# A change to a kernel

A Trainium2 kernel in raw Bass. Each change is traced through the code before it is run; then its result is given, and at the end why.

## The inputs

The reference program's inputs, by name, type and shape:

~~~text
x: float32 [3125, 128]
src: int32 [100000]
dst: int32 [100000]
edge_attr_64: float32 [100000, 64]
L0_gnn_W_self1: float32 [128, 128]
L0_gnn_W_neigh1: float32 [128, 128]
L0_gnn_b1: float32 [128]
L0_gnn_W_self2: float32 [128, 128]
L0_gnn_W_neigh2: float32 [128, 128]
L0_gnn_b2: float32 [128]
L1_gnn_W1: float32 [320, 128]
L1_gnn_b1: float32 [128]
L1_gnn_W2: float32 [128, 128]
L1_gnn_b2: float32 [128]
L1_gnn_Wn: float32 [128, 128]
L1_gnn_bn: float32 [128]
L1_gnn_gamma: float32 [128]
L1_gnn_beta: float32 [128]
L2_gnn_W: float32 [128, 128]
L2_gnn_b: float32 [128]
L2_gnn_gamma: float32 [128]
L2_gnn_beta: float32 [128]
L3_gnn_W: float32 [128, 128]
L3_gnn_b: float32 [128]
L3_gnn_gamma: float32 [128]
L3_gnn_beta: float32 [128]
L3_gnn_gin_eps: float32 [1]
~~~

## The kernel

This version passes the check below. Parts that the changes do not touch are left out, as marked.

~~~python
from contextlib import ExitStack
import concourse.bass as bass
from concourse import mybir
F32 = mybir.dt.float32
BF16 = mybir.dt.bfloat16
I32 = mybir.dt.int32
I16 = mybir.dt.int16
ALU = mybir.AluOpType
ACT = mybir.ActivationFunctionType
P = 128
N = 3125
E = 100000
D = 128
# ... lines 14 to 27 left out
CHUNKS = [(c, min(CH, NT - c)) for c in range(0, NT, CH)]
NFULL = NT // CH
PAIRS = NFULL // 2
NC = len(CHUNKS)
# ... lines 32 to 34 left out
SEG = 8
SEG0 = 9
ROUNDS = 7
RB = NB // ROUNDS
FB = RB // 2
RI = RB // 4
LAG = 2
APART = FB - 1
LATE = J * (NB + 1) + J * NB
assert NT * WIN_A <= 512 and GRP % 2 == 0 and NB == 4 * RI * ROUNDS and ROUNDS - LAG == EARLY
# ... lines 45 to 49 left out
def build(nc, t, out, x1_d, xa_d, xb_d, table_d, late_d):
    ctx = ExitStack()
    with ctx:
# ... lines 53 to 85 left out
        parts = [arena[:, 1600 * q:1600 * (q + 1)].bitcast(BF16).rearrange("p (k d) -> p k d", d=D)
                 for q in range(3)]
        xn = arena[:, 4800:8000].rearrange("p (k d) -> p k d", d=D)
# ... lines 89 to 142 left out
        res = [arena[:, a:a + 512].rearrange("p (j d) -> p j d", d=D) for a in (8000, 8512)]
# ... lines 144 to 148 left out
        res3 = res + [third(src_idx).bitcast(F32)]
# ... lines 150 to 192 left out
        hi_ready = sem("hi_ready")
        res_ready = sem("res_ready")
        mid_ready = sem("mid_ready")
        low_ready = sem("low_ready")
# ... lines 197 to 289 left out
        def blocks(eng, iteration):
            with eng.Fori(1, SEG0) as i:
                iteration(i)
            for c in range(EARLY):
                i0 = SEG0 + SEG * c
                iteration(i0, c, 0)
                iteration(i0 + 1, c, 1)
                with eng.Fori(i0 + 2, min(i0 + SEG, NB // SLOTS - 1)) as i:
                    iteration(i, c, 2, i - (i0 + 2))
# ... lines 299 to 326 left out
        def scan(eng, s, tile, before=None, after=None):
# ... lines 328 to 345 left out
        def _(sp):
# ... lines 347 to 377 left out
            load_nodes(xn, t["x"], loads[3])
# ... lines 379 to 413 left out
            sp.wait_ge(res_ready, 2 * NC)
            with sp.If_ne(flag, 0):
                scan(sp, H, scan_tile, before=store_table(xn, 1))
            load_nodes(xn, t["x"], loads[3])
# ... lines 418 to 420 left out
            sp.dma_start(x1_d[:, :].rearrange("(k p) d -> p k d", p=P), xn).then_inc(loads[5], 16)
# ... lines 422 to 451 left out
                sp.dma_start(up_x1[c], x1_d[k0 * P:(k0 + nt) * P, :].rearrange("(k p) d -> p k d", p=P)
                             ).then_inc(x1_loaded[0], 16)
            def edge_loads(i, v, b, last=False):
                if not (isinstance(i, int) and i == 0 and v < 2):
                    features(i, v, last)
                passed(sp, z_ready, i, v, back=2)
                sp.dma_start(w_e[v % 2][R:KE, :], xb_d[bass.ds(b, WIN), :]).then_inc(w_loaded[v], 16)
            with sp.If_ne(flag, 0):
                for_update()
                scan(sp, MLP, scan_tile)
            with sp.Else():
                for v in range(SLOTS):
                    edge_loads(0, v, first_bases[v])
                for_update()
                sp.dma_start(w_b[:, :], bcast(t["L1_gnn_bn"])).then_inc(bn_loaded, 16)
                x1_rows(0)
                def iteration(i, c=None, r=None, u=None):
                    b = bases(sp, base_regs, i)
                    for v in range(SLOTS):
                        edge_loads(i, v, b[v])
                    if r == 1:
                        sp.wait_ge(xb_ready, c + 1)
                        x1_rows(c + 1)
                blocks(sp, iteration)
                b = bases(sp, base_regs, NB // SLOTS - 1)
                for v in range(SLOTS):
                    edge_loads(NB // SLOTS - 1, v, b[v], last=(v == SLOTS - 1))
            phase_end(sp, 6)
            with sp.If_ne(flag, 0):
                sp.dma_start(bias_b[:, :], bcast(t["L1_gnn_bn"])).then_inc(bn_loaded, 16)
                for c, (k0, nt) in enumerate(CHUNKS):
                    sp.dma_start(x1[c], x1_d[k0 * P:(k0 + nt) * P, :].rearrange("(k p) d -> p k d", p=P)
                                 ).then_inc(x1_loaded[c > 0], 16)
                sp.dma_start(w_b[:, :], t["L2_gnn_W"]).then_inc(loads[7], 16)
            with sp.Else():
                x1_rows(NC - 1)
                sp.wait_ge(lin_ready, 3 * NC)
                sp.dma_start(w_b[:, :], t["L2_gnn_W"]).then_inc(loads[7], 16)
            sp.wait_ge(low_ready, 3 * NC)
            sp.dma_start(bias_b[:, :], bcast(t["L2_gnn_b"])).then_inc(loads[8], 16)
            sp.dma_start(gamma_b[:, :], bcast(t["L2_gnn_gamma"])).then_inc(loads[8], 16)
            sp.dma_start(beta_b[:, :], bcast(t["L2_gnn_beta"])).then_inc(loads[8], 16)
            def store_scaled():
                sp.wait_ge(gx_ready, 1)
                store_table(g_x, 2)()
            with sp.If_ne(flag, 0):
                scan(sp, X2, scan_tile, before=store_scaled)
            phase_end(sp, 7)
            sp.dma_start(w_b[:, :], t["L3_gnn_W"]).then_inc(loads[9], 16)
            sp.dma_start(cols[:, 0:1], col(t["L3_gnn_b"])).then_inc(loads[9], 16)
            sp.dma_start(cols[:, 1:2], col(t["L3_gnn_gamma"])).then_inc(loads[9], 16)
            sp.dma_start(cols[:, 2:3], col(t["L3_gnn_beta"])).then_inc(loads[9], 16)
            sp.dma_start(cols[:, 3:4], bcast(t["L3_gnn_gin_eps"])).then_inc(loads[9], 16)
            with sp.If_ne(flag, 0):
                scan(sp, X3, scan_tile, before=store_table(xn, 3))
            phase_end(sp, 8)
            for g, (k0, nt) in enumerate(PAIR):
                sp.wait_ge(out_ready, g + 1)
                if nt == 2 * CH:
                    sp.dma_start(out[k0 * P:(k0 + nt) * P, :].rearrange("(k p) d -> p k d", p=P),
                                 xn[:, k0:k0 + nt, :]).then_inc(out_stored, 16)
                else:
                    sp.dma_start(out[k0 * P:N, :], xn[0:TAIL, k0, :]).then_inc(out_stored, 16)
            sp.wait_ge(out_stored, 16 * len(PAIR))
        @block.gpsimd
        def _(pool):
            g = Count(pool, g_own)
            g.add(pool.memset(xn[:, NT - 1, :], 0.0))
            g.add(pool.memset(ident_f[:, :], 0.0))
            g.add(pool.memset(ident_h[:, :], 0.0))
            g.wait()
            g.add(pool.affine_select(out=ident_f[:, :], in_=ident_f[:, :], compare_op=ALU.not_equal, fill=1.0,
                                     base=0, pattern=[[-1, P]], channel_multiplier=1))
            g.add(pool.affine_select(out=ident_h[:, :], in_=ident_h[:, :], compare_op=ALU.not_equal, fill=1.0,
                                     base=0, pattern=[[-1, P]], channel_multiplier=1))
            g.add(pool.iota(iota_c, pattern=[[1, NT * WIN_A]], base=0, channel_multiplier=0))
            g.add(pool.iota(win_i[:, :], pattern=[[1, WIN]], base=0, channel_multiplier=0,
                            allow_small_or_imprecise_dtypes=True))
            g.add(pool.memset(ones_h[:, :], 1.0))
            g.add(pool.iota(iota_j, pattern=[[1, P], [0, J]], base=0, channel_multiplier=0,
# ... lines 532 to 554 stand in the diff
                if s == ONES:
                    return
                pool.sem_inc(gather_mark, 1)
                table = {X: t["x"], MLP: xa_d[:, :]}.get(s, table_d[:, :])
                pool.indirect_dma_start(out=g_rows[0:n, :], out_offset=None, in_=table,
                                        in_offset=bass.IndirectOffsetOnAxis(ap=g_src[0:n, 0:1], axis=0)
                                        ).then_inc(rows_gathered[s], 16)
                if s == MLP:
                    pool.indirect_dma_start(out=g_rows_b[0:n, :], out_offset=None, in_=xb_d[:, :],
                                            in_offset=bass.IndirectOffsetOnAxis(ap=g_dst[0:n, 0:1], axis=0)
                                            ).then_inc(rows_gathered[s], 16)
            def node_iota():
                g.add(pool.iota(g_iota, pattern=[[1, NP]], base=0, channel_multiplier=0,
                                allow_small_or_imprecise_dtypes=True))
            flag = is_general(pool)
            with pool.If_ne(flag, 0):
                for n in (1, 2):
                    if n == 1:
                        node_iota()
                    scan_end(pool, n)
                scan(pool, X, scan_tile)
            phase_end(pool, 3)
            with pool.If_ne(flag, 0):
                scan(pool, H, scan_tile)
            phase_end(pool, 4)
            pool.drain().then_inc(phase_ends, 1)
            for u in range(2):
                pool.wait_ge(stored[0][u], 16 * len(stores(0, u)))
            def gather(i, v):
                passed(pool, idx_ready, i, v)
                passed(pool, z_ready, i, v, back=SLOTS)
                pool.sem_inc(gather_mark, 1)
                for j in range(J):
                    pool.indirect_dma_start(out=z_e[v][:, j * D:(j + 1) * D], out_offset=None, in_=xa_d[:, :],
                                            in_offset=bass.IndirectOffsetOnAxis(ap=idx[:, v, j:j + 1], axis=0)
                                            ).then_inc(g_loaded[v], 16)
            with pool.If_ne(flag, 0):
                scan(pool, MLP, scan_tile)
            with pool.Else():
                for v in range(SLOTS):
                    gather(0, v)
                with pool.Fori(1, NB // SLOTS) as i:
                    for v in range(SLOTS):
                        gather(i, v)
            phase_end(pool, 6)
            with pool.If_ne(flag, 0):
                pool.wait_ge(update_loaded, 48)
                for c, (k0, nt) in enumerate(CHUNKS):
                    x1_wait(pool, c)
                    pool.wait_ge(lin_used, 2 * NC + c + 1)
                    pool.tensor_tensor(x1[c], x1[c], over(beta_b, nt), ALU.add).then_inc(xb_ready, 1)
                scan(pool, X2, scan_tile)
            phase_end(pool, 7)
            with pool.If_ne(flag, 0):
                scan(pool, X3, scan_tile)
            phase_end(pool, 8)
        @block.tensor
        def _(pe):
            pe.wait_ge(prep_ready, 1)
            pe.wait_ge(g_own, 9)
            n = 0
            for half in range(2):
                for a, v in enumerate((p_comb, p_lo, p_drel, p_src)):
                    if n >= 2:
                        pe.wait_ge(prep_out, n - 1)
                    for j in range(J):
                        c0 = 512 * half + j * P
                        last = pe.transpose(ps[:, n % 2, GRP * j:GRP * (j + 1)], v[0:GRP, c0:c0 + P],
                                            ident_f[0:GRP, 0:GRP])
                    last.then_inc(prep_t, 1)
                    n += 1
            phase_end(pe, 1)
            a_regs = [pe.alloc_register(f"pe_a{q}") for q in range(8)]
            base_regs = a_regs[:SLOTS]
            def counts(i, q, b, all_before=False):
                v, h, bank = unit(q), q % 4 // 2, q % 4
                if h == 0:
                    pe.wait_ge(oh_ready, 4 * i + v + 1)
                for j in (2 * h, 2 * h + 1):
                    last = pe.matmul(ps[:, bank, 0:NT * WIN_A], oh_src[v][:, :, j], oh_dst[v][:, j, :],
# ... lines 635 to 640 left out
            def c1_sum(c, terms):
                k0, nt = CHUNKS[c]
                bank = c1_banks(c)[2]
                for k, p in terms:
                    if (k, p) == (0, 0) and c > 0:
                        pe.wait_ge(c1_sum_out, c)
                    if c == 0 and p == 0 and k % CH == 0:
                        pe.wait_ge(low_ready, k // CH + 1)
                    last = pe.matmul(ps[:, bank, 0:nt * P], parts[p][:, k, :], adj[:, k, k0 * P:(k0 + nt) * P],
# ... lines 650 to 652 left out
            def c1_own(c, j):
# ... lines 654 to 656 left out
                for p in range(3):
                    last = pe.matmul(ps[:, c1_banks(c)[0], j * P:(j + 1) * P], parts[p][:, CH * c + j, :], ident_h[:, :],
# ... lines 659 to 681 left out
            for r in range(LAG):
                b = a_bases(pe, a_regs, RI * r)
                for q in range(8):
                    counts(RI * r, q, b[q], all_before=(r > 0 and q == 0))
                with pe.Fori(RI * r + 1, RI * (r + 1)) as i:
# ... lines 687 to 690 left out
            for r in range(LAG, ROUNDS):
                c = r - LAG
                for n in range(RI):
                    i = RI * r + n
                    b = a_bases(pe, a_regs, i)
                    done = 12 * n
                    for q in range(8):
                        counts(i, q, b[q], all_before=((n, q) == (0, 0)))
                        if n < RI - 1:
# ... lines 700 to 703 left out
                        elif q == 0:
                            c1_sum(c, ALL_TERMS[done:])
                        elif q < 5:
                            c1_own(c, q - 1)
                        if n == RI - 1 and q >= 4:
# ... lines 709 to 724 left out
            def scan_tile(s, i, n, first, last):
# ... lines 726 to 739 left out
                elif s != ONES:
# ... lines 741 to 749 left out
            def summed(call, i, u, c0, nt):
                w = nt * P
                b = sum_bank(call, 2 * i + u) if isinstance(i, int) else u
                pe.wait_ge(low_ready, (call + 1) * NC)
# ... lines 754 to 756 left out
            def aggregate(call, i, u, c0, nt):
                w = nt * P
                wait_from_one(pe, agg_out, call * NC + 2 * i)
                for k in range(NT):
                    if u == 0 and k % CH == 0:
                        pe.wait_ge(low_ready, call * NC + k // CH + 1)
                    for q in range(3):
                        last = pe.matmul(ps[:, u, 0:w], parts[q][:, k, :], adj[:, k, bass.ds(c0, w)],
                                         start=(k == 0 and q == 0), stop=(k == NT - 1 and q == 2))
                last.then_inc(agg_ready, 1)
            def own_t(call, c, nt):
                wait_from_one(pe, self_out, call * NC + c)
                for j in range(nt):
                    for q in range(3):
                        last = pe.matmul(ps[:, 2, j * P:(j + 1) * P],
                                         parts[q][:, bass.ds(CH * c + j, 1), :].rearrange("p a d -> p (a d)"),
# ... lines 773 to 822 left out
            def x1_transposed(n, k0, nt):
                if n >= 2:
                    pe.wait_ge(proj_ts, n - 1)
                for j in range(nt):
                    last = pe.transpose(ps[:, n % 2, j * P:(j + 1) * P], xn[:, k0 + j, :], ident_f[:, :])
# ... lines 828 to 897 left out
            def partial(c, u, third):
                w = P if isinstance(u, int) and u == NC - 1 else CH * P
                if third == 0:
                    pe.wait_ge(low_ready, 2 * NC + c + 1)
# ... lines 902 to 952 left out
            def gcn_sums(u):
# ... lines 954 to 957 left out
                for c, j in src:
                    if u == 0 and j == 0:
                        pe.wait_ge(low_ready, 2 * NC + c + 1)
# ... lines 961 to 999 left out
            for g, (k0, nt) in enumerate(PAIR):
# ... lines 1001 to 1003 left out
                for j in range(nt):
                    k = k0 + j
                    o = ps[:, 2 * (g % 2) + j // CH, (j % CH) * D:(j % CH + 1) * D]
                    for q in range(3):
                        pe.matmul(o, ident_h[:, :], parts[q][:, k, :], start=(q == 0), stop=False)
# ... lines 1009 to 1011 left out
        def _(act):
# ... lines 1013 to 1032 left out
            def x_hi(c):
                k0, nt = CHUNKS[c]
                act.activation(parts[0][:, k0:k0 + nt, :], xn[:, k0:k0 + nt, :], ACT.Copy).then_inc(hi_ready, 1)
            def x_mid(c):
                k0, nt = CHUNKS[c]
                act.wait_ge(res_ready, c + 1)
                act.activation(parts[1][:, k0:k0 + nt, :], res[c % 2][:, 0:nt, :], ACT.Copy).then_inc(mid_ready, 1)
# ... lines 1040 to 1046 left out
            def c1_relu(c):
                k0, nt = CHUNKS[c]
                act.wait_ge(c1_done, c + 1)
                act.activation(xn[:, k0:k0 + nt, :], xn[:, k0:k0 + nt, :], ACT.Relu)
# ... lines 1051 to 1061 left out
            with act.Fori(NC + 1, RI * LAG) as i:
                written(i)
            for r in range(LAG, ROUNDS):
                c = r - LAG
                with act.Fori(RI * r, RI * r + 4) as i:
# ... lines 1067 to 1069 left out
                with act.Fori(RI * r + 4, RI * (r + 1) - 1) as i:
                    written(i)
                i = RI * (r + 1) - 1
# ... lines 1073 to 1089 left out
            def split(call, scale=None):
                for c, (k0, nt) in enumerate(CHUNKS):
                    if scale is None:
                        act.activation(parts[0][:, k0:k0 + nt, :], xn[:, k0:k0 + nt, :], ACT.Copy).then_inc(hi_ready, 1)
                    else:
                        for k in range(k0, k0 + nt):
                            last = act.activation(parts[0][:, k, :], xn[:, k, :], ACT.Copy, scale=scale[:, k:k + 1])
                        last.then_inc(hi_ready, 1)
                for c, (k0, nt) in enumerate(CHUNKS):
                    act.wait_ge(res_ready, call * NC + c + 1)
                    act.activation(parts[1][:, k0:k0 + nt, :], res[c % 2][:, 0:nt, :], ACT.Copy).then_inc(mid_ready, 1)
# ... lines 1101 to 1126 left out
            def relu_pair(c, k0, nt):
                if c % 2 or c == NC - 1:
# ... lines 1129 to 1131 left out
                    act.activation(xn[:, p0:p0 + pt, :], node[:, 0:pt, :], ACT.Relu).then_inc(relu_done, 1)
# ... lines 1133 to 1189 left out
            def up_norm_2(c):
                k0, nt = CHUNKS[c]
                norm_factors()
                for j in range(nt):
                    act.activation(xn[:, k0 + j, :], up_node[c][:, j, :], ACT.Identity,
# ... lines 1195 to 1201 left out
                act.activation(up_parts[c][0], up_node[c], ACT.Copy).then_inc(hi_ready, 1)
            def up_mid(c):
                act.wait_ge(res_ready, 2 * NC + c + 1)
                act.activation(up_parts[c][1], up_node[c], ACT.Copy).then_inc(mid_ready, 1)
# ... lines 1206 to 1239 left out
            def norm_2(c):
                k0, nt = CHUNKS[c]
                norm_factors()
                if c >= 3:
                    act.wait_ge(low_ready, 2 * NC + c - 2)
                for j in range(nt):
                    act.activation(res3[c % 3][:, j, :], node3[c % 3][:, j, :], ACT.Identity,
                                   scale=scaled[:, j:j + 1], bias=scaled[:, CH + j:CH + j + 1])
                    last = act.activation(xn[:, k0 + j, :], node3[c % 3][:, j, :], ACT.Identity,
# ... lines 1249 to 1251 left out
                act.activation(parts[0][:, k0:k0 + nt, :], res3[c % 3][:, 0:nt, :], ACT.Copy).then_inc(hi_ready, 1)
            def mid(c):
                k0, nt = CHUNKS[c]
                act.wait_ge(res_ready, 2 * NC + c + 1)
                act.activation(parts[1][:, k0:k0 + nt, :], res3[c % 3][:, 0:nt, :], ACT.Copy).then_inc(mid_ready, 1)
# ... lines 1257 to 1309 left out
                               bias=cols[:, 6:7], scale=cols[:, 5:6]).then_inc(bn_relu, 1)
            for k0, nt in PAIR:
                root(nt)
        @block.vector
        def _(dve):
            own = Count(dve, v_own)
            dve.memset(cols[:, 7:8], EPS)
            dve.memset(cols[:, 6:7], 0.0).then_inc(zero_ready, 1)
            own.add(dve.memset(off[:, :], 0.0))
            dve.wait_ge(loads[0], 48)
            own.add(dve.tensor_scalar(hi_i[0:GRP, :], raw_src[0:GRP, :], 7, None, ALU.arith_shift_right))
            own.add(dve.tensor_scalar(lo_i[0:GRP, :], raw_src[0:GRP, :], P - 1, None, ALU.bitwise_and))
            own.add(dve.tensor_copy(p_src[0:GRP, :], raw_src[0:GRP, :]))
            dve.wait_ge(loads[1], 48)
            for half in range(2):
                h = slice(512 * half, 512 * half + 512)
                own.add(dve.tensor_scalar(p_drel[0:GRP, h], raw_dst[0:GRP, h],
                                        raw_dst[0:GRP, 512 * half:512 * half + 1], None, ALU.subtract))
            own.wait()
            for h in range(4):
                own.add(dve.tensor_scalar(p_rel[0:GRP, SUB * h:SUB * (h + 1)], raw_dst[0:GRP, SUB * h:SUB * (h + 1)],
                                        raw_dst[0:GRP, SUB * h:SUB * h + 1], None, ALU.subtract))
            firsts = raw_dst[0:GRP, :].rearrange("p (b h e) -> p b h e", h=2, e=SUB)[:, :, :, 0]
            for c, x, y in ((4, 1, 0), (6, 0, 1)):
                own.add(dve.tensor_tensor(off[0:GRP, c:c + 2], firsts[:, :, x], firsts[:, :, y], ALU.subtract))
            own.add(dve.tensor_copy(p_lo[0:GRP, :], lo_i[0:GRP, :]))
            own.wait()
            dve.scalar_tensor_tensor(out=p_comb[0:GRP, :], in0=hi_i[0:GRP, :], scalar=float(WIN_A),
                                     in1=p_rel[0:GRP, :], op0=ALU.mult, op1=ALU.add).then_inc(prep_ready, 1)
            own.add(dve.tensor_reduce(off[0:GRP, 1:2], p_rel[0:GRP, :], mybir.AxisListType.X, ALU.max))
            own.add(dve.tensor_reduce(off[0:GRP, 2:3], p_rel[0:GRP, :], mybir.AxisListType.X, ALU.min))
            own.add(dve.tensor_scalar(off[0:GRP, 4:6], off[0:GRP, 4:6], float(WIN - WIN_A), None, ALU.subtract))
            own.wait()
            own.add(dve.tensor_scalar(off[0:GRP, 1:2], off[0:GRP, 1:2], WIN_A - 1.0, None, ALU.subtract))
            own.add(dve.tensor_scalar(off[0:GRP, 2:3], off[0:GRP, 2:3], -1.0, None, ALU.mult))
            dve.wait_ge(loads[2], 112)
            own.add(dve.tensor_tensor(falls, base_row[:, 0:NB - 1], base_row[:, 1:NB], ALU.subtract))
            own.add(dve.tensor_tensor(nears, base_row[:, 0:NB - APART], base_row[:, APART:NB], ALU.subtract))
            own.wait()
            own.add(dve.tensor_reduce(off[0:1, 8:9], falls, mybir.AxisListType.X, ALU.max))
            own.add(dve.tensor_reduce(off[0:1, 9:10], nears, mybir.AxisListType.X, ALU.max))
            own.wait()
            own.add(dve.tensor_scalar(off[0:1, 9:10], off[0:1, 9:10], float(WIN + WIN_A), None, ALU.add))
            for c in range(EARLY):
                for o, b in ((10, settled(c) + 1), (10 + EARLY, RB * (c + LAG))):
                    own.add(dve.tensor_scalar(off[0:1, o + c:o + c + 1], base_row[0:1, b:b + 1], -1.0,
                                              float(CH * P * (c + 1)), ALU.mult, ALU.add))
            dve.memset(words(0, 3), 0)
            dve.wait_ge(prep_t, 8)
            own.wait()
            dve.memset(words(20, 22), 0)
            dve.wait_ge(prep_out, 8)
            dve.memset(src_words[:, NB, :], 0)
            for a in (comb, drel_words):
                dve.memset(a[:, NB - 1, 0:DUP // P], -1.0)
                last = dve.memset(a[0:DUP % P, NB - 1, DUP // P:DUP // P + 1], -1.0)
            last.then_inc(prep_ready, 1)
            phase_end(dve, 1)
            def onehots(i, v, r):
                s = unit_block(i, v, r)
                dve.wait_ge(oh_used, 4 * i + v + 1)
                dve.tensor_tensor(oh_src[v], iota_j, lo_h[:, bass.ds(s, 1), :].broadcast_to([P, P, J]), ALU.is_equal)
                for j in range(J):
                    last = dve.tensor_scalar(oh_dst[v][:, j, :], iota_c, comb[:, bass.ds(s, 1), j], None, ALU.is_equal)
                last.then_inc(oh_ready, 1)
            def c1_combine(c):
                k0, nt = CHUNKS[c]
                o, w, _ = c1_banks(c)
                rows = xn[:, k0:k0 + nt, :]
                dve.wait_ge(c1_deg, c + 1)
                own.add(dve.tensor_scalar(inv_deg[:, k0:k0 + nt], ps[:, 7, k0:k0 + nt], 1.0, None, ALU.max))
                own.wait()
                own.add(dve.reciprocal(inv_deg[:, k0:k0 + nt], inv_deg[:, k0:k0 + nt]))
                dve.wait_ge(low_ready, NC)
                dve.wait_ge(c1_lin, c + 1)
                own.add(dve.tensor_tensor(rows, ps[:, w, 0:nt * D].rearrange("p (j d) -> p j d", d=D),
                                          bias_b[:, :].rearrange("p (a d) -> p a d", a=1).broadcast_to([P, nt, D]), ALU.add))
                own.wait()
                for j in range(nt):
                    last = dve.scalar_tensor_tensor(out=rows[:, j, :], in0=ps[:, o, j * D:(j + 1) * D],
# ... lines 1390 to 1402 stand in the diff
                    built(r, RI * r + 3, RI * (r + 1))
            dve.wait_ge(c1_deg, NC)
            own.add(dve.tensor_reduce(off[:, 3:4], ps[:, 7, 0:NT], mybir.AxisListType.X, ALU.max))
            own.wait()
            own.add(dve.tensor_scalar(off[:, 3:4], off[:, 3:4], 255.0, None, ALU.subtract))
            own.wait()
            dve.tensor_reduce(off[:, 0:1], off[:, 1:10 + 2 * EARLY], mybir.AxisListType.X, ALU.max).then_inc(off_ready, 1)
            c1_combine(EARLY - 1)
            dve.tensor_scalar(dinv[:, :], ps[:, 7, 0:NT], 1.0, None, ALU.add).then_inc(deg_ready, 1)
            dve.wait_ge(off_t, 1)
            own.add(dve.tensor_reduce(off[0:1, 3:4], ps[0:1, 3, 0:P], mybir.AxisListType.X, ALU.max))
            own.wait()
            dve.tensor_scalar(general[:, :], off[0:1, 3:4], 0.0, None, ALU.is_gt).then_inc(general_ready, 1)
            dve.wait_ge(deg_ready, 2)
            dve.reciprocal(dinv[:, :], std_deg[:, :])
            c1_combine(EARLY)
            c1_combine(EARLY + 1)
            phase_end(dve, 2)
            def split(call, scale=None):
                def low(c):
                    k0, nt = CHUNKS[c]
                    dve.wait_ge(mid_ready, call * NC + c + 1)
                    dve.tensor_tensor(parts[2][:, k0:k0 + nt, :], res[c % 2][:, 0:nt, :], parts[1][:, k0:k0 + nt, :],
                                      ALU.subtract).then_inc(low_ready, 1)
                for c, (k0, nt) in enumerate(CHUNKS):
                    dve.wait_ge(hi_ready, call * NC + c + 1)
                    if c >= 2:
                        dve.wait_ge(low_ready, call * NC + c - 1)
                    if scale is None:
                        last = dve.tensor_tensor(res[c % 2][:, 0:nt, :], xn[:, k0:k0 + nt, :],
                                                 parts[0][:, k0:k0 + nt, :], ALU.subtract)
                    else:
                        for j in range(nt):
                            last = dve.scalar_tensor_tensor(out=res[c % 2][:, j, :], in0=xn[:, k0 + j, :],
                                                            scalar=scale[:, k0 + j:k0 + j + 1], in1=parts[0][:, k0 + j, :],
                                                            op0=ALU.mult, op1=ALU.subtract)
                    last.then_inc(res_ready, 1)
                    if c:
                        low(c - 1)
                low(NC - 1)
            roots = [0]
            def layernorm(src, dst, nt, done=None):
                for j in range(nt):
                    own.add(dve.bn_stats(stats[:, j, :], src[:, j, :]))
                own.wait()
                for j in range(nt):
                    last = dve.bn_aggr(mv[:, j, :], stats[:, j, :])
                last.then_inc(var_ready, 1)
                roots[0] += 1
                dve.wait_ge(std_ready, roots[0])
                own.add(dve.reciprocal(rstd[:, 0:nt], std[:, 0:nt]))
                own.wait()
                for j in range(nt):
                    last = dve.tensor_scalar(dst[:, j, :], src[:, j, :], mv[:, j, 0:1], rstd[:, j:j + 1],
                                             ALU.subtract, ALU.mult)
                    if done is None or j < nt - 1:
                        own.add(last)
                if done is not None:
                    last.then_inc(done, 1)
                own.wait()
            def affine(a, nt):
                for op, b in ((ALU.mult, gamma_b), (ALU.add, beta_b)):
                    own.add(dve.tensor_tensor(a[:, 0:nt, :], a[:, 0:nt, :], over(b, nt), op))
                    own.wait()
            def scan_tile(s, i, n, first, last):
                dve.wait_ge(tile_loaded[s], loaded(s) * (i + 1))
                dve.tensor_copy(g_dst_f[0:n, :], g_dst[0:n, :]).then_inc(dst_ready, 1)
                dve.wait_ge(dst_ready, s * ET + i + 1)
                if not (s == 0 and first):
                    dve.wait_ge(hot_used, s * ET + i)
                dve.tensor_scalar(g_hot[0:n, :], g_iota[0:n, :], g_dst_f[0:n, 0:1], None, ALU.is_equal
                                  ).then_inc(hot_ready, 1)
                if s == MLP:
                    dve.wait_ge(tile_pe, 4 * i + 2)
                    dve.wait_ge(rows_gathered[s], 32 * (i + 1))
                    for q, rows in enumerate((g_rows, g_rows_b)):
                        z = ps[0:n, 7, D:2 * D] if q == 0 else g_z[0:n, :]
                        if q:
                            dve.wait_ge(tile_dve, 3 * i + 1)
                        dve.tensor_tensor(g_z[0:n, :], z, rows[0:n, :], ALU.add).then_inc(tile_dve, 1)
# ... lines 1483 to 1538 left out
            for g, (k0, nt) in enumerate(PAIR):
                for c in chunks_of(g):
                    combine(1, c)
                own.add(dve.tensor_tensor(node[:, 0:nt, :], node[:, 0:nt, :], xn[:, k0:k0 + nt, :], ALU.add))
                own.wait()
                layernorm(node, xn[:, k0:k0 + nt, :], nt)
# ... lines 1545 to 1606 left out
            def up_residual(c, bank):
# ... lines 1608 to 1610 left out
                if c > 0:
                    dve.wait_ge(low_ready, 2 * NC + c)
# ... lines 1613 to 1625 left out
            def up_less_hi(c):
                dve.wait_ge(hi_ready, 2 * NC + c + 1)
                dve.tensor_tensor(up_node[c], up_node[c], up_parts[c][0], ALU.subtract).then_inc(res_ready, 1)
            def up_low(c):
                dve.wait_ge(mid_ready, 2 * NC + c + 1)
                own.wait()
                dve.tensor_tensor(up_parts[c][2], up_node[c], up_parts[c][1], ALU.subtract).then_inc(low_ready, 1)
# ... lines 1633 to 1695 left out
            def residual(c):
# ... lines 1697 to 1699 left out
                if c >= 3:
                    dve.wait_ge(hi_ready, 2 * NC + c - 2)
# ... lines 1702 to 1713 left out
            def less_hi(c):
                k0, nt = CHUNKS[c]
                dve.wait_ge(hi_ready, 2 * NC + c + 1)
                dve.tensor_tensor(res3[c % 3][:, 0:nt, :], res3[c % 3][:, 0:nt, :], parts[0][:, k0:k0 + nt, :],
                                  ALU.subtract).then_inc(res_ready, 1)
            def less_mid(c):
                k0, nt = CHUNKS[c]
                dve.wait_ge(mid_ready, 2 * NC + c + 1)
                dve.tensor_tensor(parts[2][:, k0:k0 + nt, :], res3[c % 3][:, 0:nt, :], parts[1][:, k0:k0 + nt, :],
                                  ALU.subtract).then_inc(low_ready, 1)
            def scaled_rows():
                for k in range(NT):
                    last = dve.tensor_scalar(g_x[:, k, :], xn[:, k, :], dinv[:, k:k + 1], None, ALU.mult)
# ... lines 1727 to 1750 left out
            def gcn_norms(c, nt, rows):
# ... lines 1752 to 1756 left out
                own.add(dve.tensor_tensor(some, some, xn[:, k0:k0 + nt, :], ALU.add))
                own.wait()
                layernorm(some, xn[:, k0:k0 + nt, :], nt)
# ... lines 1760 to 1833 left out
            dve.tensor_tensor(cols[:, 6:7], cols[:, 2:3], rstd[:, 1:2], ALU.subtract)
            phase_end(dve, 8)
            dve.tensor_scalar(ident_h[:, :], ident_h[:, :], 2.0, None, ALU.mult).then_inc(twice_ready, 1)
            for g, (k0, nt) in enumerate(PAIR):
                dve.wait_ge(fin_ready, g + 1)
                b = 2 * (g % 2)
                layernorm(ps[:, b:b + 2, :].rearrange("p a (j d) -> p (a j) d", d=D), xn[:, k0:k0 + nt, :], nt, done=out_ready)
# ... lines 1841 to 1864 left out
~~~

## The check

Each version is built for the chip and then run in the instruction-level simulator with its race detector on. The run must end, and the outputs must be finite and agree with the reference within bounds. A version can fail by a data race, a semaphore race, a deadlock, NaN or inf, wrong values, a read of memory that it has not written, or a refusal by the build. The simulator fills memory that was never written with NaN and refuses most reads of bytes that still belong to an earlier tile. The race detector takes semaphore waits and drains, with what follows from them, as order. Queue order serves between TensorE's matmuls and transposes, except in the row-tile case below; on another engine it does not order a compute instruction's write after an earlier compute instruction's read, whatever the distance. It also counts as data races, when nothing orders them, two engines on one PSUM bank and 32-partition quadrant, reads included; two matmuls from different row tiles of one tiling mode into one bank and quadrant; and two Pool instructions in which different Q7 cores both read or both write the same 16 partitions, the cores being counted from each operand's start partition. A wait on an engine's compute instruction covers its earlier compute instructions. Most reads of SBUF or PSUM bytes last written under another tensor's name are refused, padding included.

## Change 1, to the kernel above

~~~diff
--- before.py
+++ after.py
@@ -532,23 +532,6 @@
                             allow_small_or_imprecise_dtypes=True))
             pool.memset(words(8, 20), 0)
             phase_end(pool, 1)
-            def x_less_hi(c):
-                k0, nt = CHUNKS[c]
-                pool.wait_ge(hi_ready, c + 1)
-                if c >= 2:
-                    pool.wait_ge(low_ready, c - 1)
-                pool.tensor_tensor(res[c % 2][:, 0:nt, :], xn[:, k0:k0 + nt, :], parts[0][:, k0:k0 + nt, :],
-                                   ALU.subtract).then_inc(res_ready, 1)
-            def x_less_mid(c):
-                k0, nt = CHUNKS[c]
-                pool.wait_ge(mid_ready, c + 1)
-                pool.tensor_tensor(parts[2][:, k0:k0 + nt, :], res[c % 2][:, 0:nt, :], parts[1][:, k0:k0 + nt, :],
-                                   ALU.subtract).then_inc(low_ready, 1)
-            for c in range(NC):
-                x_less_hi(c)
-                if c:
-                    x_less_mid(c - 1)
-            x_less_mid(NC - 1)
             phase_end(pool, 2)
             def scan_tile(s, i, n, first, last):
                 pool.wait_ge(tile_loaded[s], loaded(s) * (i + 1))
@@ -1390,13 +1373,38 @@
                                                     scalar=inv_deg[:, k0 + j:k0 + j + 1], in1=rows[:, j, :],
                                                     op0=ALU.mult, op1=ALU.add)
                 last.then_inc(c1_done, 1)
+            def x_less_hi(c):
+                k0, nt = CHUNKS[c]
+                dve.wait_ge(hi_ready, c + 1)
+                if c >= 2:
+                    dve.wait_ge(low_ready, c - 1)
+                dve.tensor_tensor(res[c % 2][:, 0:nt, :], xn[:, k0:k0 + nt, :], parts[0][:, k0:k0 + nt, :],
+                                   ALU.subtract).then_inc(res_ready, 1)
+            def x_less_mid(c):
+                k0, nt = CHUNKS[c]
+                dve.wait_ge(mid_ready, c + 1)
+                dve.tensor_tensor(parts[2][:, k0:k0 + nt, :], res[c % 2][:, 0:nt, :], parts[1][:, k0:k0 + nt, :],
+                                   ALU.subtract).then_inc(low_ready, 1)
             def built(r, i0, i1):
                 with dve.Fori(i0, i1) as i:
                     for v in range(4):
                         onehots(i, v, r)
             for r in range(ROUNDS):
-                if r <= LAG:
-                    built(r, RI * r, RI * (r + 1))
+                if r == 0:
+                    for n in range(RI):
+                        for v in range(4):
+                            onehots(n, v, r)
+                        x_less_hi(n)
+                        if n:
+                            x_less_mid(n - 1)
+                elif r <= LAG:
+                    i0 = RI * r
+                    if r == 1:
+                        for v in range(4):
+                            onehots(i0, v, r)
+                        x_less_mid(NC - 1)
+                        i0 += 1
+                    built(r, i0, RI * (r + 1))
                 else:
                     built(r, RI * r, RI * r + 3)
                     c1_combine(r - LAG - 1)
~~~

### Trace

1. The hunks in order.
   - Hunk 1, Pool queue between `phase_end(pool, 1)` and `phase_end(pool, 2)`: deletes `x_less_hi`, `x_less_mid` and their driver loop. It touches `xn`, `parts[0]`, `parts[1]`, `parts[2]`, `res[0..1]`, `hi_ready`, `mid_ready`, `res_ready` and `low_ready`.
   - Hunk 2a, Vector queue: the same two functions under `dve`.
   - Hunk 2b, round 0: `built(0, 0, RI)` becomes an unrolled loop of `onehots`, `x_less_hi(n)` and `x_less_mid(n - 1)`.
   - Hunk 2c, round 1: peels `onehots(i0, v, r)`, adds `x_less_mid(NC - 1)`, then runs `built(1, i0 + 1, 2 * RI)`. Round 2 keeps the old call.

2. Constants. N = 3125 gives NT = 25. `res` holds 512 fp32 words per chunk, so CH = 4 with D = 128, and NC = 7, the last chunk having nt = 1. The block geometry is 98 groups of 1024 edges, hence NB = 196. Then RB = 28, FB = 14 and RI = 7, and 4 * 7 * 7 = 196 satisfies the assert. The loop `for n in range(RI)` makes 7 trips, one per chunk 0 to 6. RI = NC, so no chunk is missed and `CHUNKS[n]` stays in range.

3. Are the one-hot iterations all produced once? Round 0 gives i = 0..6, each with v = 0..3. Round 1 gives i = 7 by hand, then `built(1, 8, 14)`. Round 2 is `built(2, 14, 21)`. `oh_ready` still rises once per unit in the order i, v, and the waits `4 * i + v + 1` use the same i. With a Python int, `bass.ds(s, 1)` keeps the one-element dimension, so the operand shapes match the loop form. The body of `unit_block` is left out; the argument it now receives is a plain integer in place of a loop value.

4. Does a Vector wait precede its own increment? Trip n = 0: `hi_ready >= 1`, `res_ready` to 1, no low. Trip 1: `hi_ready >= 2`, `res_ready` to 2, then `x_less_mid(0)` after `mid_ready >= 1`, `low_ready` to 1. Trip 2: `low_ready >= 1`, already issued on trip 1. Trip 6: `low_ready >= 5`, met by `x_less_mid(4)` on trip 5; then `x_less_mid(5)` makes 6. After `onehots(7, ...)`, `x_less_mid(6)` waits `mid_ready >= 7` and makes 7. Every self-wait names an increment issued earlier on the queue.

5. Can Scalar and Vector block each other? Scalar's interleaving is partly left out, but `with act.Fori(NC + 1, RI * LAG)` shows that `written(0)` to `written(7)` lie before that loop, along with the x work. `x_mid(c)` waits `res_ready >= c + 1`, issued on Vector straight after `onehots(c)`. Suppose `x_mid(n - 1)` stands before `written(n)`. It needs `x_less_hi(n - 1)`, hence `onehots(n - 1)`, which needs earlier units used by TensorE, and those depend on `written` of still earlier iterations, already passed. Suppose it stands after `written(n)`. That needs counts of iteration n, fed by `onehots(n)`, which Vector issues before `x_less_mid(n - 1)`. For the last chunk, `x_mid(6)` may sit behind `written(7)`; the peeled `onehots(7)` comes ahead of `x_less_mid(6)`. Both placements advance, and this is exactly the case that the peeling serves.

6. Can TensorE block? Rounds 0 and 1 there only call `counts`, apart from a few hidden lines. The first printed `low_ready` wait is in `c1_sum(0, ...)` in round 2, needing 1 to 7. Vector reaches 7 early in round 1, with no wait on round 2 in between. No cycle follows.

7. Is `res[c % 2]` reused safely? For c = 2, `x_less_hi(2)` overwrites slot 0. Its readers are Scalar's `x_mid(0)`, covered by `mid_ready >= 1` before `x_less_mid(0)`, and Vector's own `x_less_mid(0)`, covered by `low_ready >= 1`. That cover matters, because queue order does not order a write after an earlier read here. Trip 6 on slot 0 repeats this with `low_ready >= 5`.

8. Is the same-engine read of `res` ordered? The Trainium skill's page on VectorE warns that its drain does not make a read after a write safe without a semaphore. `x_less_mid(c)` reads what `x_less_hi(c)` wrote. The chain is `res_ready` to c + 1, Scalar's `wait_ge(res_ready, c + 1)`, `mid_ready` to c + 1, Vector's `wait_ge(mid_ready, c + 1)`. Order comes back through Scalar.

9. Who wrote `xn` and `parts[0]` before Vector reads them? `x_hi(c)` reads the same `xn` chunk and writes `parts[0]`, then increments `hi_ready`; Vector waits on it. The DMA ordering is carried by Scalar's own wait, whose line is left out. Pool's tail memset of `xn[:, NT - 1, :]` precedes `phase_end(pool, 1)`, as does its `g.wait()`. Reads are under names already used by Vector.

10. Does the later overwrite of `xn` stay ordered after the new Vector reads? `c1_combine(0)` writes `rows` after `dve.wait_ge(low_ready, NC)`. The seventh increment is on `x_less_mid(6)`, issued after all `x_less_hi`, and a wait covers earlier instructions of that engine. `c1_relu` follows `c1_done`.

11. Do the removed Pool waits leave a hole? Pool now goes from `phase_end(pool, 1)` directly to `phase_end(pool, 2)`. No later Pool line leans on `hi_ready` or `mid_ready` of call 0. The phase-1 barrier should be complete before Pool adds its phase-2 count, though `phase_end` is left out. A wait on all engines for phase 2 still includes Vector, which finishes the moved work long before `phase_end(dve, 2)`. `low_ready` reaches 7 once, now from the engine whose `split(1)` continues it, so fewer sources meet its waits.

12. Operand legality: `tensor_tensor` subtract in SBUF, fp32 and bf16 inputs, start partition 0 for both, so the two-quadrant hang clause is not met. `split` has the same instruction form. These writes do not enter `own`, yet they carry their own semaphores, so `own.wait()` counts are unaltered.

13. Weighing: no fault was followed to a failure. The riskiest new access is Vector's overwrite of `res[c % 2]` from c = 2 on, closed by `dve.wait_ge(low_ready, c - 1)`; the next is `xn` in `c1_combine`, closed by `dve.wait_ge(low_ready, NC)`. The residual risk is Scalar's hidden interleaving and `unit_block` with integers. The forecast is a pass.

Verdict before the run: it passes the check (chance of passing: 88 in 100).

### Result

The version passed the check. It also gave the right result on a Trainium2 chip.

## Why change 1 passed

A near version deadlocked:

~~~text
DeadlockException: Deadlock detected!
simulate(): machine quiescent with 10 timeline(s) still parked — deadlock:
  Core 0: DVE waits for ACT, ACT waits for PE, PE waits for DVE.
  The program has branches, so an instruction said to be still to come may never run.
  Core 0: DVE is stuck at I-15604 (TensorTensor, kernel.py:1386): mid_ready (Sem140) is 6 and must be >= 7. ACT I-12684 (Activation, kernel.py:1022) would add 1, but comes 16 instructions after I-22219, where ACT is stuck; 28 more instructions would add to it.
[cut]
~~~

From that version to this one:

~~~diff
--- before.py
+++ after.py
@@ -1399,7 +1399,11 @@
                             x_less_mid(n - 1)
                 elif r <= LAG:
+                    i0 = RI * r
                     if r == 1:
+                        for v in range(4):
+                            onehots(i0, v, r)
                         x_less_mid(NC - 1)
-                    built(r, RI * r, RI * (r + 1))
+                        i0 += 1
+                    built(r, i0, RI * (r + 1))
                 else:
                     built(r, RI * r, RI * r + 3)
~~~

The place most open to breaking is the last chunk, c = NC - 1 = 6. On Vector, `x_less_mid(6)` waits `mid_ready` for 7. That increment comes from Scalar, which also waits for TensorE, whose `counts` matmuls read Vector's one-hots; the `written(i)` bodies that presumably take up those counts are left out.

In the near version, `x_less_mid(NC - 1)` stood before any one-hot of iteration 7. The message shows Vector parked with `mid_ready` at 6, needing 7. The Scalar activation that would add 1 comes 16 instructions after the one where Scalar is stuck; Scalar waits for TensorE and TensorE for Vector. Likely that Scalar wait belongs to `written(7)`, whose line is left out. TensorE's `counts` for i = 7 starts with `pe.wait_ge(oh_ready, 4 * i + v + 1)`, so 29, while iterations 0 to 6 give only 28.

This version issues `onehots(i0, v, r)` for i0 = 7 and v = 0..3 first. `oh_ready` can then reach 32, TensorE and Scalar can advance, and `mid_ready` can reach 7. `i0 += 1` keeps the loop from producing iteration 7 twice.

The deciding rule comes from the code and the message: an in-order queue must not wait for work that depends on its own later instructions.

The trace in hindsight. Step 5 decided it: it put `x_mid(6)` possibly behind `written(7)` and noted that "the peeled `onehots(7)` comes ahead of `x_less_mid(6)`", which is the cycle that the near version's message reports. Step 5 rests on left-out Scalar lines, step 6 on hidden TensorE lines, step 9 on Scalar's unprinted wait for the `xn` load, step 11 on the unseen `phase_end`, and step 3 on the unseen body of `unit_block`. The pass settles the doubts about Scalar's interleaving and the integer argument for this check, and the chip run gave the right result too.

To carry over. When work moves from one in-order queue onto another that also feeds a multi-engine pipeline, check each moved wait, above all the last chunk's after the loop, for increments that need a later instruction of the same queue.
